# A change to a kernel

A Trainium2 kernel in raw Bass. Each change is traced through the code before it is run; then its result is given, and at the end why.

## The inputs

The reference program's inputs, by name, type and shape:

~~~text
x: float32 [3125, 128]
src: int32 [100000]
dst: int32 [100000]
edge_type_4: int32 [100000]
edge_weight: float32 [100000]
L0_gnn_W1w: float32 [128, 128]
L0_gnn_W1b: float32 [128]
L0_gnn_U1w: float32 [128, 128]
L0_gnn_U1b: float32 [128]
L0_gnn_W2w: float32 [128, 128]
L0_gnn_W2b: float32 [128]
L0_gnn_U2w: float32 [128, 128]
L0_gnn_U2b: float32 [128]
L0_gnn_W3w: float32 [128, 128]
L0_gnn_W3b: float32 [128]
L0_gnn_U3w: float32 [128, 128]
L0_gnn_U3b: float32 [128]
L0_gnn_bn_g: float32 [128]
L0_gnn_bn_b: float32 [128]
L0_gnn_m_w0: float32 [128, 128]
L0_gnn_m_b0: float32 [128]
L0_gnn_m_bng: float32 [128]
L0_gnn_m_bnb: float32 [128]
L0_gnn_m_w1: float32 [128, 128]
L0_gnn_m_b1: float32 [128]
L1_gnn_W: float32 [4, 128, 128]
L1_gnn_attn_src: float32 [4, 4, 32]
L1_gnn_attn_dst: float32 [4, 4, 32]
L1_gnn_bias: float32 [128]
L1_gnn_ln_gamma: float32 [128]
L1_gnn_ln_beta: float32 [128]
L2_gnn_q_w: float32 [128, 128]
L2_gnn_q_b: float32 [128]
L2_gnn_k_w: float32 [128, 128]
L2_gnn_v_w: float32 [128, 128]
L2_gnn_out_w: float32 [128, 128]
L2_gnn_out_b: float32 [128]
L2_gnn_g1: float32 [128]
L2_gnn_b1: float32 [128]
L2_gnn_lin1_w: float32 [512, 128]
L2_gnn_lin1_b: float32 [512]
L2_gnn_lin2_w: float32 [128, 512]
L2_gnn_lin2_b: float32 [128]
L2_gnn_g2: float32 [128]
L2_gnn_b2: float32 [128]
L3_gnn_Wm: float32 [257, 128]
L3_gnn_bm: float32 [128]
L3_gnn_W1: float32 [256, 128]
L3_gnn_b1: float32 [128]
L3_gnn_W2: float32 [128, 128]
L3_gnn_b2: float32 [128]
~~~

## The kernel

This version passes the check below. Parts that the changes do not touch are left out, as marked.

~~~python
from contextlib import ExitStack, contextmanager
import concourse.bass as bass
from concourse import mybir
F32 = mybir.dt.float32
F16 = mybir.dt.float16
BF16 = mybir.dt.bfloat16
I32 = mybir.dt.int32
ALU = mybir.AluOpType
ACT = mybir.ActivationFunctionType
AX = mybir.AxisListType
P = 128
N, D, E = 3125, 128, 100000
# ... lines 13 to 15 left out
HALF = 14
BODY = 2 * HALF
TURNS = 28
T = BODY * TURNS
EP = P * T
LAST = E - (P - 1) * T
assert EP >= E and 0 < LAST <= T
RING = 4
LOOPS = T // (RING * HALF)
AHEAD = RING * HALF
assert T == LOOPS * RING * HALF
GROUP = 3
SIZES = [3, 2, 3, 2]
PER_HALF = len(SIZES)
# ... lines 30 to 43 left out
assert (NB - 1) % TOGETHER == 0
BY_SCALAR = (0, 2, 4)
BY_VECTOR = tuple(n for n in range(PLACED) if n not in BY_SCALAR)
assert all(n < PLACED - HOT_LAG for n in BY_SCALAR)
assert PLACED % HOTS == 0 and GROUPS % DEEP == 0 and POOLED % TABS == 0 and sum(SIZES) + PER_HALF == HALF and N == 2 * HALF_N + 1
REL, H1, D1 = 4, 4, 32
RH = REL * H1
# ... lines 51 to 58 left out
assert N % ID_ROW == 0
# ... lines 60 to 79 left out
    eng.nop(nofuse=True)
# ... lines 81 to 144 left out
class Arena:
    def __init__(self, m):
        self.m, self.at = m, 0
    def __call__(self, *shape, dt=F32):
# ... lines 149 to 154 left out
        assert self.at <= ARENA, self.at
# ... lines 156 to 162 left out
def setup_phase(nc, m, I):
    with phase(nc, "setup_phase") as sem:
# ... lines 165 to 185 left out
        deg, end1, tmp, ahead = (A(NB) for _ in range(4))
# ... lines 187 to 218 left out
        with nc.Block() as block:
# ... lines 220 to 366 left out
            def _(eng):
# ... lines 368 to 381 left out
                assert step(eng.tensor_copy(dstf, dst)) == S_DSTF
                assert step(eng.tensor_scalar(dst_c, dstf, float(-HALF_N), None, ALU.add)) == S_DSTC
# ... lines 384 to 389 left out
                assert step(eng.tensor_scalar(lane_i, lane_n, -1.0, 0.0, ALU.add, ALU.max)) == S_LANE
# ... lines 391 to 394 left out
                assert step(eng.tensor_tensor(whole, dstf[:, T - 1:T], prev_lastf, ALU.is_equal)) == S_WHOLE
# ... lines 396 to 407 left out
                def starts(g):
# ... lines 409 to 411 left out
                    step(eng.tensor_tensor(ahead[:, at], start_f[:, at], spare_start[:, at], ALU.subtract))
# ... lines 413 to 415 left out
                    step(eng.scalar_tensor_tensor(out=tmp[:, at], in0=deg[:, at], scalar=1.0, in1=ahead[:, at], op0=ALU.min, op1=ALU.mult))
# ... lines 417 to 452 left out
assert NB % BY == 0
# ... lines 454 to 456 left out
assert CLEARING < EARLY <= ZEROED and EARLY - 2 <= GROUPED
SMALL = len(COLUMNS) + 1 + len(ROWS) + 1 + 5 + 1
def grouped(g):
    first = (g // PER_HALF) * HALF + sum(SIZES[:g % PER_HALF]) + g % PER_HALF
    return list(range(first, first + SIZES[g % PER_HALF]))
# ... lines 462 to 465 left out
def layer0_edges(nc, m, I):
    with phase(nc, "layer0_edges") as sem:
# ... lines 468 to 484 left out
        assert A.at <= IDS_AT
        ps = m.psum
        sums = ps[:, 7, 0:GROUP * SLOT].rearrange("p (k c) -> p k c", c=SLOT)
        first = sem("lane_first_row")
# ... lines 489 to 512 left out
        with nc.Block() as block:
# ... lines 514 to 563 left out
            def _(eng):
                eng.indirect_dma_start(out=xr[1][:, HALF - 1, :], out_offset=None, in_=I["x"],
                                       in_offset=bass.IndirectOffsetOnAxis(ap=m.lane_first[:, 0:1], axis=0)).then_inc(first, 16)
# ... lines 567 to 591 left out
            def _(eng):
# ... lines 593 to 602 left out
                eng.wait_ge(first, 16)
# ... lines 604 to 768 left out
    def __init__(self, eng, sem, start=0):
        self.eng, self.sem, self.n = eng, sem, start
# ... lines 771 to 781 left out
    for step in range(len(CHUNKS) + len(stages) - 1):
# ... lines 783 to 785 left out
def layer0_nodes(nc, m, I):
    with phase(nc, "layer0_nodes") as sem:
# ... lines 788 to 790 left out
        assert len(agg) == TABS
# ... lines 792 to 804 left out
        ed = A(NB, RH)
# ... lines 806 to 841 left out
        with nc.Block() as block:
            @block.sync
            def _(eng):
# ... lines 845 to 854 left out
                eng.dma_start(m.dst1.rearrange("(b p) f -> p b f", p=P), ed).then_inc(ed_stored, 16)
# ... lines 856 to 859 left out
            def _(eng):
                for b in range(NB):
                    eng.wait_ge(ed_made, b + 1)
                    eng.indirect_dma_start(out=m.seg_dst, out_offset=bass.IndirectOffsetOnAxis(ap=m.start[:, b:b + 1], axis=0),
                                           in_=ed[:, b, :], in_offset=None).then_inc(scattered, 16)
# ... lines 865 to 976 left out
            def _(eng):
# ... lines 978 to 1008 left out
                    v.then(eng.tensor_tensor(sd_b, mv_b[:, 0:1], scale, ALU.mult))
                    eng.tensor_tensor(shift, c(b), sd_b, ALU.subtract).then_inc(scaled, 1)
                    eng.wait_ge(scaled, 1)
                for k, (at, n) in enumerate(CHUNKS):
                    f, o, x, u = (t[:, at:at + n] for t in (fT, oT, m.xT, uT))
                    eng.wait_ge(f_made, k + 1)
                    v.then(eng.tensor_tensor(f, f, x, ALU.subtract))
                    v.then(eng.tensor_tensor(f, f, u, ALU.mult))
                    eng.tensor_tensor(o, f, x, ALU.add).then_inc(o_made, 1)
                    moments(o_made, oT, k)
                norm(var1, root1, scale1, "L0_gnn_bn_g", "L0_gnn_bn_b")
                for k in range(NCH):
                    moments(g_made, gT, k)
                norm(var2, root2, scale2, "L0_gnn_m_bng", "L0_gnn_m_bnb")
                def outputs(k):
                    b0, b1 = blocks(k)
                    eng.wait_ge(y_sum, k + 1)
                    eng.tensor_tensor(y[:, b0:b1, :], ps[:, 2 + k % 2, 0:CHUNKS[k][1]].rearrange("p (b f) -> p b f", f=D), m.xN[:, b0:b1, :], ALU.add).then_inc(y_made, 1)
                    eng.wait_ge(y_made, k + 1)
                    for b in range(b0, b1):
                        v.put(eng.bn_stats(st_n[:, b, :], y[:, b, :]))
                    v.wait()
                    for b in range(b0, b1):
                        v.put(eng.bn_aggr(mv_n[:, b, :], st_n[:, b, :]))
                    v.wait()
                    eng.engine_nop().then_inc(varn, 1)
                def norm_behind(k):
                    b0, b1 = blocks(k)
                    eng.wait_ge(rootn, k + 1)
                    v.then(eng.reciprocal(sd_n[:, b0:b1], sd_n[:, b0:b1]))
                    for b in range(b0, b1):
                        v.put(eng.tensor_scalar(m.xN[:, b, :], y[:, b, :], mv_n[:, b, 0:1], sd_n[:, b:b + 1], ALU.subtract, ALU.mult))
                    v.wait()
                    eng.engine_nop().then_inc(x_made, 1)
                def scores(k):
                    for b in range(*blocks(k)):
                        eng.wait_ge(tab_sum, b + 1)
                        if b >= TAB_TILES:
                            eng.wait_ge(stored[b % TAB_TILES], 16 * (b // TAB_TILES))
                        sc = ps[:, 6 + b % 2, 0:2 * RH]
                        eng.tensor_copy(own_scores[b % TAB_TILES], sc[:, 0:RH].rearrange("p (r h) -> p r h", h=H1)).then_inc(tab_e, 1)
                        eng.tensor_copy(ed[:, b, :], sc[:, RH:2 * RH]).then_inc(ed_made, 1)
                in_turns((outputs, None, norm_behind, None, scores))
class LoopSteps(Steps):
    def __init__(self, eng, sem, before):
        Steps.__init__(self, eng, sem)
        self.before = before
    def wait(self):
        self.eng.wait_ge(self.sem, self.before + self.n)
FLOOR = -1e28
COLS = HALF + 1
def maxima_step(eng, step, resets, e, fwd, top, gap):
    n = fwd.shape[1] * COLS
    def flat(t):
        return t.rearrange("p a t -> p (a t)")
    if step == 0:
        return eng.tensor_copy(e[:, :, 0:1], fwd[:, :, HALF:COLS])
    if step == 1:
        return eng.tensor_tensor_scan(flat(fwd), resets[:, 0:n], flat(e), -BIG, ALU.add, ALU.max)
    if step == 2:
# ... lines 1069 to 1077 stand in the diff
APART = HALF - DIRECT
MASKED1 = REL * APART
IN_PSUM = 6
WEIGHED1 = 2
def layer1_edges(nc, m, I):
    with phase(nc, "layer1_edges") as sem:
        A = Arena(m)
        states = A(2 * HALF * R1)
        rows = [states[:, h * HALF * R1:(h + 1) * HALF * R1].rearrange("p (t f) -> p t f", f=R1) for h in range(2)]
        ed_in = [A(HALF, RH) for _ in range(RING)]
        ed = [A(RH, COLS) for _ in range(2)]
        apart_sb = A(HALF - IN_PSUM, REL * D)
        apart = [apart_sb[:, t, :] if t < HALF - IN_PSUM else m.psum[:, 8 - HALF + t, :] for t in range(HALF)]
        feat = [A(HALF, HS) for _ in range(RING - 1)]
        W = HALF * HS
        feat.append(m.xT[:, 0:W].rearrange("p (t f) -> p t f", f=HS))
        e, fwd, *top = ([m.xT[:, W + k * RH * COLS:W + (k + 1) * RH * COLS].rearrange("p (a t) -> p a t", t=COLS) for k in range(4)]
                        + [A(RH, COLS) for _ in range(2)])
        gap = [A(RH, COLS) for _ in range(2)]
        ex = [m.psum[:, h, 0:RH * COLS].rearrange("p (a t) -> p a t", t=COLS) for h in range(2)]
        sums = [A(RH, COLS) for _ in range(2)]
        weight = [m.psum[:, h, RH * COLS:RH * COLS + APART * H1].rearrange("p (t a) -> p t a", a=H1) for h in range(2)]
        old = m.lane_end[:, 0:REL * D]
        keeps = [A(HALF) for _ in range(2)]
        all_keeps = [A(RH * COLS) for _ in range(RING)]
        resets = [A(RH * COLS + 1) for _ in range(2)]
        hot = [A(HALF, REL) for _ in range(2)]
        idx = [A(HALF, dt=I32) for _ in range(RING)]
        ed_first = A(RH)
        SUM, MAX = REL * D, REL * D + RH
        ed_landed, ed_first_in = [sem(f"dst_scores_landed{k}") for k in range(RING)], sem("first_scores_landed")
        begun, ed_turned = sem("buffers_begun"), sem("dst_scores_turned")
        all_kept = sem("keeps_spread")
        scored, weighed, summed = sem("score_steps"), sem("weight_steps"), sem("sum_steps")
        exped, hot_made, masked, filled = sem("exponentials"), sem("relations_staged"), sem("features_apart"), sem("state_columns_filled")
        direct, carried = sem("last_columns_apart"), sem("running_maxima_carried")
        marks, kept = sem("resets_staged"), sem("keeps_staged")
        staged = [sem(f"indices_staged{k}") for k in range(RING)]
        landed = [sem(f"features_landed{k}") for k in range(RING)]
        stored, rows_free = sem("states_stored"), sem("states_free")
        def nth(i, k):
            return i * RING + k
        def half(i, k):
            return (i + k // RING, k % RING)
        def sums_before(i, k):
            return i * (RING * SUMS1) + (k + 1) * SUMS1
        def weighed_before(i, k):
            return i * (RING * WEIGHED1) + (RING + k) * WEIGHED1
        def masked_before(i, k):
            return i * (RING * MASKED1) + (RING + k) * MASKED1
        def edges(i, k):
            return bass.ds(i * (RING * HALF) + k * HALF, HALF)
        def inner(t):
            return t[:, :, 1:COLS].rearrange("p a t -> p t a")
        with nc.Block() as block:
            @block.sync
            def _(eng):
                def load(i, k):
                    eng.dma_start(ed_in[k % RING], lanes(m.seg_dst)[:, edges(i, k), :]).then_inc(ed_landed[k % RING], 16)
                def turn(i, last):
# ... lines 1138 to 1148 left out
                with eng.Fori(0, LOOPS - 1) as i:
                    turn(i, False)
                turn(LOOPS - 1, True)
            @block.gpsimd
            def _(eng):
                eng.indirect_dma_start(out=ed_first, out_offset=None, in_=m.dst1,
                                       in_offset=bass.IndirectOffsetOnAxis(ap=m.lane_first[:, 0:1], axis=0)).then_inc(ed_first_in, 16)
                with eng.Fori(0, LOOPS) as i:
                    for k in range(RING):
                        hold(eng, staged[k], i + 1)
                        hold(eng, masked, masked_before(i, k) - (RING - 1) * MASKED1)
                        hold(eng, direct, DIRECT * (nth(i, k) + 1))
                        for j in range(HALF):
                            eng.indirect_dma_start(out=feat[k][:, j, :], out_offset=None, in_=m.table1,
                                                   in_offset=bass.IndirectOffsetOnAxis(ap=idx[k][:, j:j + 1], axis=0)).then_inc(landed[k], 16)
            @block.scalar
            def _(eng):
                def over_heads(t):
                    return t[:, 0:RH * COLS].rearrange("p (a t) -> p a t", t=COLS)[:, :, 1:COLS]
                def stage_resets(i, k):
                    eng.activation(over_heads(resets[k % 2]), spread(m.reset[:, edges(i, k)], 1, [P, RH, HALF]), ACT.Copy).then_inc(marks, 1)
                def spread_keeps(i, k):
                    eng.activation(over_heads(all_keeps[k % RING]), spread(m.keep[:, edges(i, k)], 1, [P, RH, HALF]), ACT.Copy).then_inc(all_kept, 1)
                def stage_keeps(i, k):
                    eng.activation(keeps[k % 2], m.keep[:, edges(i, k)], ACT.Copy).then_inc(kept, 1)
                def turn_scores(i, k, before):
                    hold(eng, ed_landed[k], 16 * i + 16)
                    eng.activation(ed[k % 2][:, :, 1:COLS], ed_in[k].rearrange("p t a -> p a t"), ACT.Copy).then_inc(ed_turned, 1)
                    eng.activation(ed[k % 2][:, :, 0], before, ACT.Copy).then_inc(ed_turned, 1)
                def fill(k):
                    eng.activation(rows[k % 2][:, :, SUM:MAX], inner(sums[k % 2]), ACT.Copy).then_inc(filled, 1)
                    eng.activation(rows[k % 2][:, :, MAX:R1], inner(top[k]), ACT.Copy).then_inc(filled, 1)
                for k in range(RING):
                    eng.activation(idx[k], m.src_rel[:, k * HALF:(k + 1) * HALF], ACT.Copy).then_inc(staged[k], 1)
                eng.nop().then_inc(masked, RING * MASKED1)
                eng.nop().then_inc(direct, DIRECT * RING)
                eng.wait_ge(begun, 10)
                for k in range(AHEAD1):
                    spread_keeps(0, k)
                eng.wait_ge(ed_first_in, 16)
                turn_scores(0, 0, ed_first)
                for k in range(2):
                    stage_resets(0, k)
                stage_keeps(0, 0)
                eng.wait_ge(scored, 2)
                turn_scores(0, 1, ed[0][:, :, HALF])
                def exponentials(i, k):
                    hold(eng, landed[k], 16 * HALF * (i + 1))
                    eng.activation(idx[k], m.src_rel[:, edges(i, RING + k)], ACT.Copy).then_inc(staged[k], 1)
                    hold(eng, scored, SCORES1 * nth(i, k) + SCORES1 + 1)
                    hold(eng, masked, masked_before(i, k) - MASKED1)
                    eng.activation(hot[k % 2], m.other_rel[:, edges(i, k), :], ACT.Relu, bias=m.ones[:, 0:1]).then_inc(hot_made, 1)
                    eng.activation(ex[k % 2], gap[k % 2], ACT.Exp, scale=-1.0).then_inc(exped, 1)
                    eng.activation(e[:, :, 0:1], fwd[:, :, HALF:COLS], ACT.Copy).then_inc(carried, 1)
                    stage_resets(*half(i, k + 2))
                def set_apart(i, k, ts):
                    for t in ts:
                        eng.wait_ge(summed, sums_before(i, k) - SUMS1 + OLD1 + t + 1)
                        for r in range(REL):
                            eng.activation(apart[t][:, r * D:(r + 1) * D], feat[k][:, t, 0:D], ACT.Copy, scale=hot[k % 2][:, t, r:r + 1]).then_inc(masked, 1)
                def turn(i, last):
                    for k in range(RING):
                        eng.wait_ge(hot_made, nth(i, k) + 1)
                        eng.wait_ge(weighed, weighed_before(i, k) + 2)
                        set_apart(i, k, range(APART // 2))
                        if k + 1 < RING or not last:
                            exponentials(*half(i, k + 1))
                        set_apart(i, k, range(APART // 2, APART))
                        hold(eng, summed, sums_before(i, k))
                        if k + AHEAD1 < RING or not last:
                            spread_keeps(*half(i, k + AHEAD1))
                            hold(eng, scored, SCORES1 * nth(i, k + AHEAD1 - 1) + 2)
                            turn_scores(*half(i, k + AHEAD1), ed[(k + AHEAD1 - 1) % 2][:, :, HALF])
                        stage_keeps(*half(i, k + 1))
# ... lines 1223 to 1230 stand in the diff
                eng.wait_ge(summed, sums_before(LOOPS, 0))
                fill(RING - 1)
            @block.vector
            def _(eng):
                f = Steps(eng, begun)
                for keeps_of in all_keeps:
                    f.put(eng.memset(keeps_of, 0.0))
                for h in range(2):
                    f.put(eng.memset(resets[h], -BIG))
                    f.put(eng.memset(sums[h], 0.0))
                f.put(eng.memset(e[:, :, 0:1], -BIG))
                f.put(eng.memset(top[RING - 1], -BIG))
                eng.wait_ge(begun, 10)
                eng.engine_nop().then_inc(carried, 1)
                eng.engine_nop().then_inc(rows_free, 3)
                eng.engine_nop().then_inc(scored, 1)
                eng.engine_nop().then_inc(weighed, RING * WEIGHED1)
                eng.engine_nop().then_inc(summed, SUMS1)
                f.then(eng.memset(rows[1][:, HALF - 1, :], 0.0))
                def score(i, k, step):
                    now = e[:, :, 1:COLS]
                    eng.wait_ge(scored, SCORES1 * nth(i, k) + step + 1)
                    if step == 0:
                        eng.wait_ge(ed_turned, 2 * nth(i, k) + 2)
                        eng.wait_ge(all_kept, nth(i, k) + 1)
                        ed_cols = ed[k % 2].rearrange("p a t -> p (a t)")
                        ins = eng.tensor_tensor_scan(ed_cols, all_keeps[k], ed_cols, 0.0, ALU.mult, ALU.add)
                    elif step == 1:
                        eng.wait_ge(landed[k], 16 * HALF * (i + 1))
                        eng.wait_ge(marks, nth(i, k) + 1)
                        ins = eng.tensor_tensor(now, feat[k][:, :, D:HS].rearrange("p t a -> p a t"), ed[k % 2][:, :, 1:COLS], ALU.add)
                    elif step == 2:
                        ins = eng.scalar_tensor_tensor(out=now, in0=now, scalar=0.2, in1=now, op0=ALU.mult, op1=ALU.max)
                    else:
                        if step == 3:
                            eng.wait_ge(carried, nth(i, k) + 1)
                        ins = maxima_step(eng, step - 2, resets[k % 2], e, fwd, top[k], gap[k % 2])
                    ins.then_inc(scored, 1)
                def weigh(i, k, step):
                    if step == 0:
                        eng.wait_ge(exped, nth(i, k) + 1)
                        eng.tensor_reduce(weight[k % 2], ex[k % 2][:, :, 1:APART + 1].rearrange("p (r a) t -> p t a r", a=H1), AX.X, ALU.add).then_inc(weighed, 1)
                    else:
                        eng.wait_ge(weighed, weighed_before(i, k) + 1)
                        by_head = feat[k][:, 0:APART, 0:D].rearrange("p t (a d) -> p t a d", d=D1)
                        eng.tensor_tensor(by_head, by_head, spread(weight[k % 2], 3, [P, APART, H1, D1]), ALU.mult).then_inc(weighed, 1)
                def weigh_apart(i, k):
                    for t in range(APART, HALF):
                        ins = eng.tensor_tensor(apart[t].rearrange("p (r a d) -> p r a d", a=H1, d=D1),
# ... lines 1280 to 1286 stand in the diff
                    eng.wait_ge(rows_free, nth(i, k) + 2)
                    eng.wait_ge(kept, nth(i, k) + 1)
                    eng.wait_ge(all_kept, nth(i, k) + 1)
                    v.put(eng.tensor_tensor(old.rearrange("p (a d) -> p a d", d=D1), before[:, 0:SUM].rearrange("p (a d) -> p a d", d=D1),
                                            ex[h][:, :, 0:1].broadcast_to([P, RH, D1]), ALU.mult))
                    v.wait()
                    v.then(eng.tensor_tensor(ex[h][:, :, 0], ex[h][:, :, 0], sums[1 - h][:, :, HALF], ALU.mult))
                    if not first:
                        eng.wait_ge(filled, 2 * nth(i, k))
                    v.put(eng.tensor_tensor_scan(sums[h].rearrange("p a t -> p (a t)"), all_keeps[k], ex[h].rearrange("p a t -> p (a t)"), 0.0, ALU.mult, ALU.add))
                    for j in range(HALF):
                        if j < APART:
                            eng.wait_ge(masked, masked_before(i, k) + REL * (j + 1))
                        elif j == APART:
                            eng.wait_ge(direct, DIRECT * (RING + nth(i, k) + 1))
# ... lines 1302 to 1318 stand in the diff
                    add_up(0, k, first=k == 0)
                with eng.Fori(1, LOOPS - 1) as i:
# ... lines 1321 to 1327 stand in the diff
def carry_sums(nc, m, states, chunks, heads):
    with phase(nc, f"carry_sums_{heads}") as sem:
        A = Arena(m)
        W, C, H, DH = chunks * P, chunks, heads, P // heads
        R = W + 2 * C * H
        wide = [A(3, P) for _ in range(C)]
        run = [A(3, P + 1) for _ in range(C)]
        ex = [A(2, P) for _ in range(C)]
        add = [A(2, P) for _ in range(C)]
        row = A(R)
        new_max = A(C * H)
        dm = A(2, C * H)
        part = A(W + C * H)
        ps = m.psum
        assert A.at <= KEPT_AT
        kept_in = m.arena[:, KEPT_AT:KEPT_AT + NB * D].rearrange("p (b f) -> p b f", f=D)
        bias = m.rows[:, ROWS.index("L1_gnn_bias"), :]
        row_in, fixed = sem("first_rows_landed"), sem("first_rows_fixed")
        vec = sem("vector_steps")
        wide_made, turned = sem("states_spread"), sem("states_turned")
        exps_of, exped = sem("exponents"), sem("exponentials")
        run_made, back = sem("lanes_summed"), sem("lane_sums_turned")
        merge_of, merge_exp = sem("merge_exponents"), sem("merge_exponentials")
        merged = sem("rows_merged")
        def head(k, t):
            return t.rearrange("p (a d) -> p a d", d=DH)[:, :, 0]
        with nc.Block() as block:
            @block.gpsimd
            def _(eng):
                eng.indirect_dma_start(out=row, out_offset=None, in_=states,
                                       in_offset=bass.IndirectOffsetOnAxis(ap=m.first_end[:, 0:1], axis=0)).then_inc(row_in, 16)
                eng.wait_ge(merged, 1)
                eng.indirect_dma_start(out=states, out_offset=bass.IndirectOffsetOnAxis(ap=m.first_fix[:, 0:1], axis=0),
                                       in_=row, in_offset=None).then_inc(fixed, 16)
                eng.wait_ge(fixed, 16)
            @block.tensor
            def _(eng):
                for c in range(C):
                    eng.wait_ge(wide_made, c + 1)
                    for k in range(3):
                        t = eng.transpose(ps[:, c, k * P:(k + 1) * P], wide[c][:, k, :], m.ident[:, :])
                    t.then_inc(turned, 1)
                for c in range(C):
                    eng.wait_ge(run_made, c + 1)
                    for k in range(3):
                        t = eng.transpose(ps[:, 4 + c, k * P:(k + 1) * P], run[c][:, k, 0:P], m.ident[:, :])
                    t.then_inc(back, 1)
            @block.scalar
            def _(eng):
                for c in range(C):
                    eng.wait_ge(exps_of, c + 1)
                    eng.activation(ex[c], ex[c], ACT.Exp).then_inc(exped, 1)
                eng.wait_ge(merge_of, 1)
                eng.activation(dm, dm, ACT.Exp).then_inc(merge_exp, 1)
            @block.vector
            def _(eng):
                v = Steps(eng, vec)
                end = m.lane_end
                for c in range(C):
                    v.put(eng.tensor_copy(wide[c][:, 0, :], end[:, c * P:(c + 1) * P]))
# ... lines 1388 to 1437 left out
def layer1_nodes(nc, m, I):
    with phase(nc, "layer1_nodes") as sem:
# ... lines 1440 to 1458 left out
        assert A.at <= KEPT_AT
# ... lines 1460 to 1619 left out
def layer2_edges(nc, m, I):
    with phase(nc, "layer2_edges") as sem:
# ... lines 1622 to 1641 left out
        scored, summed = sem("score_steps_of_this_half"), sem("sum_steps_of_this_half")
# ... lines 1643 to 1651 left out
        def half(i, k):
            return (i + k // RING, k % RING)
        def edges(i, k):
            return bass.ds(i * (RING * HALF) + k * HALF, HALF)
        with nc.Block() as block:
            @block.sync
            def _(eng):
# ... lines 1659 to 1671 left out
                with eng.Fori(0, LOOPS - 1) as i:
                    turn(i, False)
                turn(LOOPS - 1, True)
            @block.gpsimd
            def _(eng):
                eng.indirect_dma_start(out=q[RING - 1][:, HALF - 1, :], out_offset=None, in_=m.query2,
                                       in_offset=bass.IndirectOffsetOnAxis(ap=m.lane_first[:, 0:1], axis=0)).then_inc(q_first, 16)
                with eng.Fori(0, LOOPS) as i:
# ... lines 1680 to 1686 left out
            def _(eng):
# ... lines 1688 to 1693 left out
                def keep_query(i, k, before):
                    eng.activation(by_edge[:, 0, :], before, ACT.Copy).then_inc(last_kept, 1)
                    eng.wait_ge(q_in[k], 16 * i + 16)
                    eng.wait_ge(last_kept, i * RING + k + 1)
                    eng.activation(by_edge[:, 1:COLS, :], q[k], ACT.Copy).then_inc(in_psum, 1)
                eng.wait_ge(begun, 7)
                for k in range(2):
                    stage_marks(k, edges(0, k))
                eng.wait_ge(q_first, 16)
                keep_query(0, 0, q[RING - 1][:, HALF - 1, :])
                def turn(i, last):
                    for k in range(RING):
                        h = k % 2
                        hold(eng, landed[k], 16 * HALF * (i + 1))
                        eng.activation(idx[k], m.src[:, edges(i, RING + k)], ACT.Copy).then_inc(staged[k], 1)
                        hold(eng, scores_made, nth(i, k) + 2)
                        eng.activation(ex[h], gap[h], ACT.Exp, scale=-1.0).then_inc(exped, 1)
                        stage_marks(k, edges(i, k + 2))
                        if k + 1 < RING or not last:
                            keep_query(*half(i, k + 1), by_edge[:, HALF, :])
                        hold(eng, olds_made, nth(i, k) + 1)
                        eng.activation(keeps[h], m.keep[:, edges(i, k)], ACT.Copy).then_inc(kept, 1)
                        eng.wait_ge(rows_free, i * RING + k + 1)
                        eng.activation(rows[h][:, :, SUM:MAX], gap[h][:, :, 1:COLS].rearrange("p a t -> p t a"), ACT.Exp, scale=-1.0).then_inc(filled, 1)
                        eng.activation(rows[h][:, :, MAX:R2], top[h][:, :, 1:COLS].rearrange("p a t -> p t a"), ACT.Copy).then_inc(filled, 1)
                with eng.Fori(0, LOOPS - 1) as i:
                    turn(i, False)
                turn(LOOPS - 1, True)
            @block.vector
            def _(eng):
                f = Steps(eng, begun)
                for h in range(2):
                    f.put(eng.memset(resets[h], -BIG))
                    f.put(eng.memset(all_keeps[h], 0.0))
                f.put(eng.memset(fwd, -BIG))
                f.put(eng.memset(rows[1][:, HALF - 1, 0:MAX], 0.0))
                f.put(eng.memset(rows[1][:, HALF - 1, MAX:R2], -BIG))
                f.wait()
                for k in range(RING):
                    eng.engine_nop().then_inc(free[k], 1)
                eng.engine_nop().then_inc(rows_free, 2)
                eng.engine_nop().then_inc(scores_made, 1)
                eng.engine_nop().then_inc(olds_made, 1)
                eng.engine_nop().then_inc(sums_made, 1)
                def score(i, k, step):
                    if step:
                        eng.wait_ge(scored, step)
                    else:
                        hold(eng, scores_made, nth(i, k) + 1)
                        eng.sem_clear(scored)
                    if step == 0:
                        eng.wait_ge(in_psum, i * RING + k + 1)
                        eng.wait_ge(marks, 2 * RING * i + 2 * k + 2)
                        ins = eng.tensor_tensor_scan(query, all_keeps[k % 2].rearrange("p f t -> p (f t)"), query, 0.0, ALU.mult, ALU.add)
                    elif step == 1:
                        eng.wait_ge(landed[k], 16 * HALF * (i + 1))
                        ins = eng.tensor_tensor(prod, by_edge[:, 1:COLS, :], kv[k][:, :, 0:D], ALU.mult)
                    elif step == 2:
                        ins = eng.tensor_reduce(e[:, :, 1:COLS].rearrange("p a t -> p t a"), prod.rearrange("p t (a d) -> p t a d", d=D2), AX.X, ALU.add)
# ... lines 1753 to 1759 stand in the diff
                    row, before = rows[h], rows[1 - h][:, HALF - 1, :]
                    eng.wait_ge(exped, i * RING + k + 1)
                    eng.wait_ge(rows_free, i * RING + k + 1)
                    v.put(eng.tensor_tensor(row[:, :, 0:D].rearrange("p t (a d) -> p t a d", d=D2),
                                            kv[k][:, :, D:2 * D].rearrange("p t (a d) -> p t a d", d=D2),
                                            spread(ex[h][:, :, 1:COLS].rearrange("p a t -> p t a"), 3, [P, HALF, H2, D2]), ALU.mult))
                    v.put(eng.tensor_tensor(old[:, 0:SUM].rearrange("p (a d) -> p a d", d=D2), before[:, 0:SUM].rearrange("p (a d) -> p a d", d=D2),
                                            ex[h][:, :, 0:1].broadcast_to([P, H2, D2]), ALU.mult))
                    v.then(eng.tensor_tensor(old[:, SUM:MAX], before[:, SUM:MAX], ex[h][:, :, 0], ALU.mult))
                    eng.nop(nofuse=True).then_inc(free[k], 1)
                    eng.nop(nofuse=True).then_inc(olds_made, 1)
                    eng.wait_ge(kept, i * RING + k + 1)
                    eng.wait_ge(filled, 2 * RING * i + 2 * k + 2)
                    for j in range(HALF):
                        v.wait()
                        v.put(eng.scalar_tensor_tensor(out=row[:, j, 0:MAX], in0=row[:, j - 1, 0:MAX] if j else old, scalar=keeps[h][:, j:j + 1],
                                                       in1=row[:, j, 0:MAX], op0=ALU.mult, op1=ALU.add))
                        if scores and 2 <= j < 2 + SCORES2:
                            score(*half(i, k + 1), j - 2)
                    v.wait()
                    eng.nop(nofuse=True).then_inc(sums_made, 1)
                    assert v.n == SUMS2
                for step in range(SCORES2):
                    score(0, 0, step)
                with eng.Fori(0, LOOPS - 1) as i:
                    for k in range(RING):
                        add_up(i, k)
                for k in range(RING):
                    add_up(LOOPS - 1, k, scores=k + 1 < RING)
                f.then(eng.tensor_copy(m.lane_end[:, 0:R2], rows[1][:, HALF - 1, :]))
def layer2_nodes(nc, m, I):
    with phase(nc, "layer2_nodes") as sem:
        A = Arena(m)
        st = A(NB, R2)
        big = A(4 * NP)
        q, y = (big[:, j * NP:(j + 1) * NP].rearrange("p (b f) -> p b f", f=D) for j in range(2))
        aT, sT = (big[:, j * NP:(j + 1) * NP] for j in range(2, 4))
        kvn = A(NB, 2 * D)
        hid = [kvn[:, 8 * k:8 * k + 8, :].rearrange("p b f -> p (b f)").rearrange("p (j n) -> p j n", j=FF) for k in range(2)]
        out = kvn[:, 16:20, :].rearrange("p b f -> p (b f)").rearrange("p (a b f) -> p a b f", a=2, f=D)
        own = A(NB, H2)
        top = A(NB, H2)
        ex = A(2, NB * H2)
        den = A(NB, H2)
        st_b = A(len(REALCH), 6)
        mv_b = A(2)
        sd_b, scale, shift = A(1), A(1), A(1)
        st_n = A(NB, 6)
        mv_n = A(NB, 2)
        sd_n = A(NB)
        ps = m.psum
        SUM, MAX = D, D + H2
        aN = st[:, :, 0:D]
        bT = aT
        def c(name):
            k = COLUMNS.index(name)
            return m.cols[:, k:k + 1]
        NCH = len(CHUNKS)
        state_in = [sem(f"states_landed{k}") for k in range(NCH)]
# ... lines 1819 to 2042 left out
def layer3_edges(nc, m, I):
    with phase(nc, "layer3_edges") as sem:
# ... lines 2045 to 2079 left out
        with nc.Block() as block:
# ... lines 2081 to 2174 left out
            def _(eng):
                def block_sums(g, n, first=False, last=False):
                    for p, part in enumerate(part_cols):
                        for c, w in CHOPS:
                            t = eng.matmul(found[:, c:c + w], part[:, bass.ds(g * (TOGETHER * D) + n * D, D)],
                                           hot_cols[:, bass.ds(g * (TOGETHER * BATCH) + n * BATCH + c, w)],
                                           start=(first and p == 0), stop=(last and n == TOGETHER and p == 2))
# ... lines 2182 to 2185 left out
                with eng.Fori(1, TURNS) as i:
                    eng.wait_ge(hot_made, i * NB - NB + 1)
                    block_sums(0, 0, first=True)
# ... lines 2189 to 2201 left out
            def _(eng):
# ... lines 2203 to 2221 left out
                def half(i, h, n, before, hots):
                    eng.wait_ge(scanned, 2 * i + h + 1)
                    eng.wait_ge(landed[h], 16 * before)
                    eng.wait_ge(scaled, 2 * i + h + 1)
                    eng.tensor_tensor(by_edge[:, 1:n + 1, :], feat[h][:, 0:n, :], by_edge[:, 1:n + 1, :], ALU.add).then_inc(summed, 1)
                    eng.tensor_copy(by_edge[:, 0, :], maxima[1 - h][:, :, HALF]).then_inc(carried, 1)
                    if n < HALF:
                        eng.wait_ge(turned, i + 1)
                        eng.wait_ge(vals_staged, i + 1)
                        for j in range(n, HALF):
                            s = h * HALF + j
                            eng.scalar_tensor_tensor(out=by_edge[:, j + 1, :], in0=m.edge_w[:, :], scalar=act_vals[:, s:s + 1],
                                                     in1=rows_found[:, j - n, :], op0=ALU.mult, op1=ALU.add).then_inc(found_summed, 1)
                    for hot_of in hots[:1]:
                        one_hot(*hot_of)
                    eng.wait_ge(spread_out[h], i + 1)
                    eng.wait_ge(carried, 2 * i + h + 1)
                    eng.wait_ge(summed, 2 * i + h + 2)
                    if n < HALF:
                        eng.wait_ge(found_summed, i * FOUND + 1)
                    eng.wait_ge(turned_back[h], i)
                    eng.tensor_tensor_scan(maxima[h].rearrange("p f t -> p (f t)"), resets[h].rearrange("p f t -> p (f t)"),
                                           msg, -BIG, ALU.add, ALU.max).then_inc(scanned, 1)
                    for hot_of in hots[1:]:
                        one_hot(*hot_of)
                EARLY = HALF - 1
                eng.wait_ge(ids_made, 1)
                half(0, 0, HALF, HALF, [(1, b) for b in range(EARLY)])
                split()
                half(0, 1, HALF, HALF, [(1, b) for b in range(EARLY, NB)])
                with eng.Fori(1, TURNS - 1) as i:
                    half(i, 0, HALF, i * HALF + HALF, [(i + 1, b) for b in range(EARLY)])
                    half(i, 1, HALF - FOUND, i * (HALF - FOUND) + HALF, [(i + 1, b) for b in range(EARLY, NB)])
                last = TURNS - 1
                half(last, 0, HALF, last * HALF + HALF, [])
                half(last, 1, HALF - FOUND, last * (HALF - FOUND) + HALF, [])
                eng.wait_ge(scanned, 2 * TURNS + 1)
                f.then(eng.tensor_copy(m.lane_end[:, 0:D], maxima[1][:, :, HALF]))
def layer3_nodes(nc, m, I, result):
    with phase(nc, "layer3_nodes") as sem:
# ... lines 2262 to 2282 left out
        with nc.Block() as block:
# ... lines 2284 to 2339 left out
            def _(eng):
# ... lines 2341 to 2349 left out
                def root(k):
                    first, last = blocks(k)
                    eng.wait_ge(varn, k + 1)
                    eng.activation(sd_n[:, first:last], mv_n[:, first:last, 1], ACT.Sqrt, bias=m.eps[:, 0:1]).then_inc(rootn, 1)
# ... lines 2354 to 2438 left out
~~~

## The check

Each version is built for the chip and then run in the instruction-level simulator with its race detector on. The run must end, and the outputs must be finite and agree with the reference within bounds. A version can fail by a data race, a semaphore race, a deadlock, NaN or inf, wrong values, a read of memory that it has not written, or a refusal by the build. The simulator fills memory that was never written with NaN and refuses most reads of bytes that still belong to an earlier tile.

## Change 1, to the kernel above

~~~diff
--- before.py
+++ after.py
@@ -1069,9 +1069,8 @@
         return eng.tensor_tensor_scan(flat(top)[:, ::-1], resets[:, 1:n + 1][:, ::-1], flat(fwd)[:, ::-1], -BIG, ALU.add, ALU.max)
     return eng.scalar_tensor_tensor(out=gap, in0=top, scalar=FLOOR, in1=e, op0=ALU.max, op1=ALU.subtract)
 SCORES1 = 3 + 3
-AHEAD1 = 3
-WEIGH_AT, SCORE_AT = 3, 7
-assert SCORE_AT + SCORES1 <= HALF
+AHEAD1 = 2
+WEIGH_AT = 9
 OLD1 = 3
 SUMS1 = OLD1 + HALF
 DIRECT = 3
@@ -1223,8 +1222,6 @@
                         eng.wait_ge(rows_free, nth(i, k) + 1)
                         fill((k - 1) % RING)
                 exponentials(0, 0)
-                eng.wait_ge(scored, SCORES1 + 2)
-                turn_scores(0, 2, ed[1][:, :, HALF])
                 with eng.Fori(0, LOOPS - 1) as i:
                     turn(i, False)
                 turn(LOOPS - 1, True)
@@ -1280,7 +1277,7 @@
                                                 spread(feat[k][:, t, 0:D].rearrange("p (a d) -> p a d", d=D1), 1, [P, REL, H1, D1]),
                                                 spread(ex[k % 2][:, :, t + 1].rearrange("p (r a) -> p r a", a=H1), 3, [P, REL, H1, D1]), ALU.mult)
                         ins.then_inc(direct, 1)
-                def add_up(i, k, scores=True, weighs=True, first=False):
+                def add_up(i, k, ahead=True, first=False):
                     v = LoopSteps(eng, summed, sums_before(i, k))
                     h = k % 2
                     row, before = rows[h], rows[1 - h][:, HALF - 1, :]
@@ -1302,17 +1299,16 @@
                         v.wait()
                         v.put(eng.scalar_tensor_tensor(out=row[:, j, 0:SUM], in0=row[:, j - 1, 0:SUM] if j else old, scalar=keeps[h][:, j:j + 1],
                                                        in1=apart[j], op0=ALU.mult, op1=ALU.add))
+                        if ahead and j < SCORES1:
+                            score(*half(i, k + 1), j)
                         if j == 1:
                             weigh_apart(i, k)
-                        if weighs and WEIGH_AT <= j < WEIGH_AT + WEIGHED1:
+                        if ahead and WEIGH_AT <= j < WEIGH_AT + WEIGHED1:
                             weigh(*half(i, k + 1), j - WEIGH_AT)
-                        if scores and SCORE_AT <= j < SCORE_AT + SCORES1:
-                            score(*half(i, k + 2), j - SCORE_AT)
                     v.wait()
                     assert v.n == SUMS1
-                for k in range(2):
-                    for step in range(SCORES1):
-                        score(0, k, step)
+                for step in range(SCORES1):
+                    score(0, 0, step)
                 for step in range(WEIGHED1):
                     weigh(0, 0, step)
                 for k in range(RING):
@@ -1321,7 +1317,7 @@
                     for k in range(RING):
                         add_up(i, k)
                 for k in range(RING):
-                    add_up(LOOPS - 1, k, scores=k + 2 < RING, weighs=k + 1 < RING)
+                    add_up(LOOPS - 1, k, ahead=k + 1 < RING)
                 eng.wait_ge(filled, 2 * nth(LOOPS, 0) + 2)
                 f.then(eng.tensor_copy(m.lane_end[:, 0:R1], rows[1][:, HALF - 1, :]))
 KEPT_AT = ARENA - NB * D
@@ -1753,7 +1749,7 @@
                     else:
                         ins = maxima_step(eng, step - 3, resets[k % 2], e, fwd, top[k % 2], gap[k % 2])
                     ins.then_inc(scores_made if step == SCORES2 - 1 else scored, 1)
-                def add_up(i, k, scores=True, weighs=True):
+                def add_up(i, k, scores=True):
                     eng.sem_clear(summed)
                     v = Steps(eng, summed)
                     h = k % 2
~~~

### Trace

1. The hunks in order.
 - Constants: `AHEAD1` goes from 3 to 2, `WEIGH_AT` from 3 to 9, and `SCORE_AT` with its assert is removed. This touches the lead of `all_keeps` and `ed`.
 - Scalar prologue: the wait `scored >= SCORES1 + 2` and `turn_scores(0, 2, ...)` are removed. This touches `ed[0]`, `ed_turned` and `ed_landed[2]`.
 - `add_up` signature in `layer1_edges`: `ahead` replaces `scores` and `weighs`.
 - Body of `add_up`: `score(*half(i, k + 1), j)` now runs at j = 0..5, after that j's sum. `weigh` runs at j = 9, 10. The two-ahead score is removed. This touches `e`, `fwd`, `top`, `gap`, `ed`, `scored` and `weighed`.
 - Vector prologue: only `score(0, 0, 0..5)` is left, where halves 0 and 1 were both scored.
 - Tail: `ahead=k + 1 < RING`.
 - `layer2_edges`: `add_up` loses `weighs`.

2. Numbers. `RING` = 4, `HALF` = 14, `DIRECT` = 3, so `APART` = 11. `REL` = 4 gives `MASKED1` = 44. `SCORES1` = 6, `OLD1` = 3 and `SUMS1` = 17. `T` = 784 and `LOOPS` = 14. `APART // 2` = 5.

3. Scalar prologue. `spread_keeps(0, 0)` and `spread_keeps(0, 1)` bring `all_kept` to 2. `turn_scores(0, 0, ed_first)` brings `ed_turned` to 2, and two `stage_resets` bring `marks` to 2. After `eng.wait_ge(scored, 2)`, `turn_scores(0, 1, ed[0][:, :, HALF])` brings `ed_turned` to 4. Does it read a finished `ed[0]`? `scored` starts at 1 and reaches 2 when score step 0, the scan in place over `ed[0]`, completes. The wait covers the read.

4. Vector prologue. `score(0, 0, step)` waits for `scored` 1..6 and leaves it at 7. Step 3 needs `carried >= 1`, supplied by the initial `engine_nop`. Then `weigh(0, 0, 0)` waits for `exped >= 1`. On scalar, `exponentials(0, 0)` needs `scored >= 0 + 6 + 1 = 7`, which is met, and `masked >= 176 - 44 = 132`, met by the `nop` that adds 176. It increments `hot_made`, `exped` and `carried` (now 2), and stages resets for half 2 into `resets[0]`. Half 0's readers of `resets[0]` finished at `scored` = 7. The two weigh steps leave `weighed` at 8 + 2 = 10.

5. Removed block: the waits that go with it. The prologue's `scored >= 8` protected `ed[0]` against being overwritten for half 2. Its replacement is inside `turn(0)` at k = 0: `spread_keeps(*half(i, 2))`, then `hold(eng, scored, SCORES1 * nth(i, 1) + 2)` = 8, then `turn_scores` into `ed[0]`. Half 0's last reader of `ed[0]` is score step 1 (done at `scored` 3). Half 1's step 0 is done at 8, and `ed[1]` column `HALF` is ready then. The data ordering holds.

6. First `turn` on scalar, k = 0. `hot_made >= 1` holds. `weighed >= weighed_before(0, 0) + 2` = 8 + 2 = 10 holds. `set_apart(0, 0, range(5))` handles t = 0..4. Each t waits for `summed >= 17 - 17 + 3 + t + 1`, at most 8, against an initial 17. Each t makes 4 increments, so `masked` goes from 176 to 196. The next call is `exponentials(0, 1)`; `set_apart` for t = 5..10 comes only after it.

7. `exponentials(0, 1)`. `landed[1]` comes from the gathers of half 1, whose holds on `masked` (220 - 132 = 88) and `direct` (6) are met by the initial increments. Then `hold(eng, scored, SCORES1 * nth(i, k) + SCORES1 + 1)` is 6 + 6 + 1 = 13. That is the completion of score step 5 of half 1, the one that writes `gap[1]`.

8. Who now raises `scored` to 13? `add_up(0, 0)` runs with `ahead=True`. Its entry waits hold: `rows_free >= 2` (initial 3), `kept >= 1`, `all_kept >= 1`. The loop, by hand:
 - j = 0: needs `masked >= 176 + 4` = 180, met; sum; `score(0, 1, 0)` waits for `scored >= 7`, `ed_turned >= 4` and `all_kept >= 2`, all met; `scored` becomes 8.
 - j = 1: `masked >= 184`; `score(0, 1, 1)` needs `landed[1]` and `marks >= 2`; 9. Then `weigh_apart` raises only `direct`.
 - j = 2: 188; 10.
 - j = 3: 192; step 3 needs `carried >= 2`, met; 11.
 - j = 4: 196; 12.
 - j = 5: `eng.wait_ge(masked, masked_before(i, k) + REL * (j + 1))` = 176 + 24 = 200.

9. Is 200 reachable? Scalar has made 196 and is held at `scored >= 13`. The increment from 12 to 13 is `score(0, 1, 5)`, placed after the j = 5 wait and the j = 5 sum on the vector queue. The increments from 196 to 200 are the t = 5 activations, placed after `exponentials(0, 1)` on the scalar queue. The printed increments of `masked` are the initial `nop` and `set_apart`; `weigh_apart` uses `direct`. The Trainium skill's VectorE and ScalarE pages describe these queues as strict FIFO ("TensorE: Matmul & The Clock Gate"), so neither engine can run its later instruction first. Each waits for the other.

10. Could the split be off by one? `range(APART // 2)` is range(5), last t = 4. The score call stands below `v.put(...)` of the same j, so step 5 does come after the wait for t = 5. Before the change this was open: half 1 was scored in the prologue, so 13 already stood when `exponentials(0, 1)` asked, and later halves were scored two ahead. The cycle is new. Lines 1138 to 1148 on sync are left out; they hold the loads and stores of that engine, and nothing printed makes sync a source of `masked` or `scored`.

11. Could a race be met before the stall? Scalar's write of `e[:, :, 0:1]` for half 0 follows `scored` 7 and is disjoint from `now` (columns 1..14); the scan waits for `carried`, which also orders `fwd`. `ex[0]` is written before `exped` 1. `set_apart` for t = 0..4 writes `apart_sb`, which is SBUF, while vector reads `ex[0]` in PSUM bank 0, so no bank is shared. `weigh_apart` at j = 1 writes banks 5, 6 and 7, and scalar has not reached its PSUM columns t = 8..10. No conflict appears here.

12. Remaining places. In a middle trip the relation would be the same: the 6th step asked for before t = 5 is set apart. In the tail, k = 3 has `ahead` false and scalar skips `exponentials`, which agrees. In `layer2_edges` the printed body and calls never use `weighs`. `WEIGH_AT` 9 and 10 fit under `HALF`; the weigh of half 1 would need `exped` 2, which sits behind the same stalled call.

13. Weighing. The one fault found is certain on every schedule and is met in the first `add_up` of `layer1_edges`: vector at `masked >= 200` with 196 present, scalar at `scored >= 13` with 12 present. No data fault appears earlier. The forecast is that the run will stop in a deadlock.

Verdict before the run: it deadlocks (chance of passing: 3 in 100).

### Result

The version deadlocked.

~~~text
DeadlockException: Deadlock detected!
simulate(): machine quiescent with 5 timeline(s) still parked — deadlock:
  Core 0: ACT waits for DVE, DVE waits for ACT.
  The program has branches, so an instruction said to be still to come may never run.
  Core 0: ACT is stuck at I-4639 (EventSemaphore, just after kernel.py:1196): layer1_edges_score_steps (Sem108) is 12 and must be >= 13. DVE I-5544 (TensorScalarPtr, kernel.py:1070) would add 1, but comes 2 instructions after I-5541, where DVE is stuck; 60 more instructions would add to it.
  Core 0: DVE is stuck at I-5541 (EventSemaphore, just before kernel.py:1300): layer1_edges_features_apart (Sem113) is 196 and must be >= 200. ACT I-4587 (Activation, kernel.py:1207) adds 1 on each pass of its loop, and ACT is stuck in that loop at I-4639; 351 more instructions would add to it.
  Core 0: SP is stuck at I-4134 (EventSemaphore, just after kernel.py:1135): layer1_edges_sum_steps (Sem110) is 25 and must be >= 34. DVE I-5542 (TensorScalarPtr, kernel.py:1300) would add 1, but comes 1 instruction after I-5541, where DVE is stuck; 195 more instructions would add to it.
  Core 0: PE is stuck at I-6734 (EventSemaphore): barrier_Pool_Activation_PE_DVE_SP_release (Sem97) is 0 and must be >= 1. PL I-6741 (EventSemaphore, just before kernel.py:88) would add 4, but comes 135 instructions after I-4317, where PL is stuck; 15 more instructions would add to it.
  ... the rest is left out
~~~

## Trying a fix

Step 9 found this cycle: ACT holds `layer1_edges_score_steps` at 12 for 13, and DVE holds `layer1_edges_features_apart` at 196 for 200. Column 5 must be set apart before `exponentials`. Splitting `set_apart` at `SCORES1` supplies it and keeps the one-half lead and `j < SCORES1`.

~~~diff
--- before.py
+++ after.py
@@ -1210,8 +1210,8 @@
                         eng.wait_ge(hot_made, nth(i, k) + 1)
                         eng.wait_ge(weighed, weighed_before(i, k) + 2)
-                        set_apart(i, k, range(APART // 2))
+                        set_apart(i, k, range(SCORES1))
                         if k + 1 < RING or not last:
                             exponentials(*half(i, k + 1))
-                        set_apart(i, k, range(APART // 2, APART))
+                        set_apart(i, k, range(SCORES1, APART))
                         hold(eng, summed, sums_before(i, k))
                         if k + AHEAD1 < RING or not last:
~~~

Six columns bring `masked` to 200 before `exponentials(0, 1)`, so the vector queue can pass j = 5 and raise `scored` to 13. The later columns and the weighing at j = 9 then follow `exped`. The total per half stays 44, and column 5 already waits for its previous sum. The remaining risk is a second fault behind the stall, mainly in the sync engine's left-out waits. The printed buffer orderings hold across turns and in the tail, so a pass is likely. Chance of passing: 90 in 100.

The patched version passed the check.

The pass confirms that six columns before `exponentials` break the cycle; the patched version was not run on a chip. The patch cures the fault and keeps the change's one-half lead. The four activations of column 5 now precede the exponentials. "Column 5 must be set apart before `exponentials`" holds only while score step 5 stays behind the j = 5 wait; placing that step above the wait would break the cycle too.

## Why change 1 failed

The deciding rule is from the Trainium skill, on its TensorE and PSUM pages: the ScalarE and VectorE queues are strict FIFO, so nothing later overtakes a blocked wait. The kernel before the change has the same split of `set_apart`. There the prologue scored halves 0 and 1 and later halves were scored two ahead, which protected these lines. A chip would hang too (not run).

The trace in hindsight. The forecast of a deadlock was right, for the real cause. Steps 8 and 9 decided it.

Step 9 misattributes its rule: "VectorE and ScalarE pages describe these queues as strict FIFO". The words stand on the TensorE page it names in brackets and on the PSUM page.

Step 5 is incomplete in "Half 0's last reader of `ed[0]` is score step 1": ACT's `turn_scores(0, 1, ed[0][:, :, HALF])` reads it as well. That read precedes the overwrite and is covered by `ed_turned` 4 before `scored` 8.

Step 10 left sync's unseen lines open. The message closes this: SP itself waits for `summed`, 25 against 34, and DVE would supply it. The pass of the patched version agrees: no sync line was touched.

To carry over. When a change interleaves the steps that another engine waits for with a loop that itself waits for that engine, count for each step which of the other engine's increments the loop has already demanded, and check that they are issued before that engine waits for the step.
